# A change to a kernel

A Trainium2 kernel in Tile. Each change is traced through the code before it is run; then its result is given, and at the end why.

## The kernel

This version passes the check below. Lines that stand in the diff are not repeated here, as marked.

~~~python
from contextlib import ExitStack
from itertools import chain
import concourse.bass as bass
import concourse.tile as tile
from concourse import mybir
from concourse._compat import with_exitstack
# ... lines 7 to 12 stand in the diff
PSUM = bass.MemoryType.PSUM
DRAM = bass.MemoryType.DRAM
P = 128
C = 256
KC = C // P
L = 1024
HL = 512
NG = 16
HEADS, DH = 4, 32
INNER = HEADS * DH
NJ = L // P
DI = 512
ND = DI // P
# ... lines 26 to 31 stand in the diff
    ("b_out", KC), ("b_ff2", KC), ("g1", KC), ("beta1", KC), ("g2", KC), ("beta2", KC),
    ("b_ff1", 1), ("conv_b", ND), ("dt_b", ND), ("D", ND),
    ("conv_w", ND * CONV), ("rel_h", KC * 32), ("rel_w", KC * 32), ("A_log", ND * NS),
):
    _COLS[_name] = (_n, _w)
    _n += _w
NV = _n
@with_exitstack
def attention_then_scan_kernel(
    ctx: ExitStack,
    tc: tile.TileContext,
    x: bass.AP,
    pos: bass.AP,
    w_qk: bass.AP,
    w_v: bass.AP,
    w_out: bass.AP,
    w_ff1: bass.AP,
    w_ff2: bass.AP,
    w_gate: bass.AP,
    w_in: bass.AP,
    w_x: bass.AP,
    w_dt: bass.AP,
    w_o: bass.AP,
    gate_bias: bass.AP,
    vecs: bass.AP,
    out: bass.AP,
):
    nc = tc.nc
    B = x.shape[0]
# ... lines 61 to 121 stand in the diff
        return wide.tile([P, L + 2 + CONV], F32, name=name, tag="wide")[:, :n]
    def hwork(name):
# ... lines 124 to 211 stand in the diff
                    nc.tensor.matmul(
# ... lines 213 to 223 stand in the diff
                    nc.tensor.matmul(
# ... lines 225 to 258 stand in the diff
                        i = hf * (NJ // 2) + c
# ... lines 260 to 342 stand in the diff
                for k in range(KC):
                    nc.tensor.matmul(
# ... lines 345 to 367 stand in the diff
                for d in range(ND):
                    nc.tensor.matmul(
# ... lines 370 to 496 stand in the diff
    import numpy as np
    import concourse.bacc as bacc
    from concourse.bass_utils import run_bass_kernel_spmd
    a0 = {k[8:]: np.asarray(v) for k, v in inputs.items() if k.startswith("L0_conv_")}
    a1 = {k[8:]: np.asarray(v) for k, v in inputs.items() if k.startswith("L1_conv_")}
    x = np.asarray(inputs["x"])
    B = x.shape[0]
    def by_part(v, k):
        return v.reshape(k, P, -1).transpose(1, 0, 2).reshape(P, -1)
    qkv = a0["w_qkv"].reshape(C, 3, HEADS, DH)
    parts = {
        "b_out": by_part(a0["b_out"], KC), "b_ff2": by_part(a0["b_ff2"], KC),
        "g1": by_part(a0["g1"], KC), "beta1": by_part(a0["beta1"], KC),
        "g2": by_part(a0["g2"], KC), "beta2": by_part(a0["beta2"], KC),
        "b_ff1": by_part(a0["b_ff1"], 1),
        "conv_b": by_part(a1["conv_b"], ND), "dt_b": by_part(a1["dt_proj_b"], ND),
        "D": by_part(a1["D"], ND), "conv_w": by_part(a1["conv_w"], ND),
        "rel_h": by_part(a1["rel_h"], KC), "rel_w": by_part(a1["rel_w"], KC),
        "A_log": by_part(a1["A_log"], ND),
    }
    arrays = {
        "x": x.reshape(B, C, L),
        "pos": a0["pos_embedding"][0].T,
        "w_qk": qkv[:, :2].transpose(0, 2, 1, 3).reshape(C, 2 * INNER),
        "w_v": qkv[:, 2].reshape(C, INNER),
        "w_out": a0["w_out"],
        "w_ff1": a0["w_ff1"],
        "w_ff2": a0["w_ff2"],
        "w_gate": a1["gate_w"].transpose(1, 2, 0),
        "w_in": a1["in_proj_w"].T,
        "w_x": a1["x_proj_w"].T,
        "w_dt": a1["dt_proj_w"].T,
        "w_o": a1["out_proj_w"].T,
        "gate_bias": a1["gate_b"][None],
        "vecs": np.concatenate([parts[n] for n in _COLS], axis=1),
    }
    arrays = {f"in_{k}_dram": np.ascontiguousarray(v) for k, v in arrays.items()}
    nc = bacc.Bacc("TRN2", target_bir_lowering=False, num_devices=1)
    args = [
        nc.dram_tensor(k, v.shape, mybir.dt.from_np(v.dtype), kind="ExternalInput").ap()
        for k, v in arrays.items()
    ]
    args.append(nc.dram_tensor("out_0_dram", (B, C, L), F32, kind="ExternalOutput").ap())
    with tile.TileContext(nc) as tc:
        attention_then_scan_kernel(tc, *args)
    r = run_bass_kernel_spmd(nc, [arrays], core_ids=[0])
    return r.results[0]["out_0_dram"].reshape(x.shape)
~~~

## The check

Each version is built for the chip and then run in the instruction-level simulator with its race detector on. The run must end, and the outputs must be finite and agree with the reference within bounds. A version can fail by a data race, a semaphore race, a deadlock, NaN or inf, wrong values, a read of memory that it has not written, or a refusal by the build. The simulator fills memory that was never written with NaN and refuses most reads of bytes that still belong to an earlier tile. Tile gives a tile its slot at its first write; tiles of one tag take their slots in the order in which the code first writes them, while other ready work may be reordered; a deadlock over slots is found when the kernel is built.

## Change 1, to the kernel above

~~~diff
--- before.py
+++ after.py
@@ -7,6 +7,7 @@
 from concourse.bass import ds, ts
 from concourse.masks import make_identity
 F32 = mybir.dt.float32
+BF16 = mybir.dt.bfloat16
 AF = mybir.ActivationFunctionType
 ALU = mybir.AluOpType
 AX = mybir.AxisListType
@@ -26,6 +27,10 @@
 NS = 64
 RANK = 16
 CONV = 4
+TB = 256
+NT = L // TB
+SLOTS = 32
+UNITS = ND * NT * 2 * 8
 _COLS = {}
 _n = 0
 for _name, _w in (
@@ -61,61 +66,21 @@
     def pool(name, bufs, **kw):
         return ctx.enter_context(tc.tile_pool(name=name, bufs=bufs, **kw))
     const = pool("const", 1)
-    xres = pool("xres", 2)
-    xpads = pool("xpads", 2)
-    wide = pool("wide", 10)
-    upool = pool("upool", 2 * ND)
-    dtp = pool("dtp", 1)
-    dels = pool("dels", 2)
+    wts = pool("wts", 1)
+    wide = pool("wide", 8)
     half = pool("half", 4)
-    ptp = pool("ptp", 3)
+    pcp = pool("pcp", 2)
+    ptp = pool("ptp", 4)
     small = pool("small", 2)
-    scan = pool("scan", 2)
-    bcd = pool("bcd", 2, space=DRAM)
-    mm = pool("mm", 3, space=PSUM)
+    dutp = pool("dutp", 5)
+    blk = pool("blk", 2)
+    hst = pool("hst", 1)
+    dram = pool("dram", 2, space=DRAM)
+    dram1 = pool("dram1", 1, space=DRAM)
+    aps = pool("aps", 4, space=PSUM)
+    yps = pool("yps", 1, space=PSUM)
     accp = pool("accp", 1, space=PSUM)
-    yps = pool("yps", 1, space=PSUM)
-    vec = const.tile([P, NV], F32, name="vec")
-    nc.sync.dma_start(vec, vecs)
-    def col(name, i=0, n=1):
-        o, w = _COLS[name]
-        assert i + n <= w
-        return vec[:, o + i : o + i + n]
-    def weight(name, src, k):
-        t = const.tile([P, k, src.shape[-1]], F32, name=name)
-        nc.sync.dma_start(t, src.rearrange("(k p) e -> p k e", p=P))
-        return t
-    wqk_s = weight("wqk_s", w_qk, KC)
-    wv_s = weight("wv_s", w_v, KC)
-    wout_s = weight("wout_s", w_out, 1)
-    wff1_s = weight("wff1_s", w_ff1, KC)
-    wff2_s = weight("wff2_s", w_ff2, 1)
-    win_s = weight("win_s", w_in, KC)
-    wx_s = weight("wx_s", w_x, ND)
-    wo_s = weight("wo_s", w_o, ND)
-    wg_s = const.tile([P, KC, 3, C], F32, name="wg_s")
-    nc.sync.dma_start(wg_s, w_gate.rearrange("(k p) t o -> p k t o", p=P))
-    wdt_s = const.tile([RANK, DI], F32, name="wdt_s")
-    nc.sync.dma_start(wdt_s, w_dt)
-    gate_b = const.tile([P, HL], F32, name="gate_b")
-    for q in range(2):
-        nc.sync.dma_start(gate_b[:, ts(q, C)], gate_bias.partition_broadcast(P))
-    ident = const.tile([P, P], F32, name="ident")
-    make_identity(nc, ident)
-    fold = const.tile([P, 2, P], F32, name="fold")
-    nc.vector.memset(fold, 0.0)
-    for i in range(2):
-        for j in range(2):
-            nc.vector.tensor_copy(
-                fold[ts(j, 64), i, ts(i, 64)], ident[ts(j, 64), ts(j, 64)]
-            )
-    avg = const.tile([P, P], F32, name="avg")
-    nc.vector.memset(avg, 1.0 / C)
-    eps = const.tile([P, 1], F32, name="eps")
-    nc.vector.memset(eps, 1e-5)
-    a_neg = const.tile([P, ND * NS], F32, name="a_neg")
-    nc.scalar.activation(a_neg, col("A_log", 0, ND * NS), AF.Exp)
-    nc.vector.tensor_scalar(a_neg, a_neg, -1.0, None, ALU.mult)
+    mm = pool("mm", 2, space=PSUM)
     def psum(name, dims=P):
         return mm.tile([P, HL], F32, name=name, tag="mm")[:dims]
     def work(name, n=L):
@@ -124,88 +89,178 @@
         return half.tile([P, HL], F32, name=name, tag="half")
     def hs(h):
         return ts(h, HL)
+    vec = const.tile([P, NV], F32, name="vec")
+    nc.sync.dma_start(vec, vecs)
+    def col(name, i=0, n=1):
+        o, w = _COLS[name]
+        assert i + n <= w
+        return vec[:, o + i : o + i + n]
+    gate_b = const.tile([P, HL], F32, name="gate_b")
+    for q in range(2):
+        nc.sync.dma_start(gate_b[:, ts(q, C)], gate_bias.partition_broadcast(P))
+    ident = const.tile([P, P], F32, name="ident")
+    make_identity(nc, ident)
+    avg = const.tile([P, P], F32, name="avg")
+    nc.vector.memset(avg, 1.0 / C)
+    eps = const.tile([P, 1], F32, name="eps")
+    nc.vector.memset(eps, 1e-5)
+    cwh = const.tile([P, ND * CONV], F32, name="cwh")
+    nc.vector.tensor_scalar(cwh, col("conv_w", 0, ND * CONV), 0.5, None, ALU.mult)
+    cbh = const.tile([P, ND], F32, name="cbh")
+    nc.vector.tensor_scalar(cbh, col("conv_b", 0, ND), 0.5, None, ALU.mult)
+    a_neg = work("a_neg", ND * NS)
+    nc.scalar.activation(a_neg, col("A_log", 0, ND * NS), AF.Exp)
+    nc.vector.tensor_scalar(a_neg, a_neg, -1.0, None, ALU.mult)
+    acol = const.tile([P, DI // 2], F32, name="acol")
+    for k in range(ND):
+        ps = psum("acol_ps")
+        for j in range(2):
+            nc.tensor.matmul(
+                ps[ts(j, NS), :64], a_neg[:, ts(k, NS)], ident[:, j:P:2], start=True, stop=True
+            )
+        nc.scalar.copy(acol[:, ts(k, 64)], ps[:, :64])
+    pick = const.tile([96, 16, 2, NS], BF16, name="pick")
+    for p in range(3):
+        r = ts(p, 32)
+        v = ident[r, r].rearrange("p (i j) -> p i j", j=2)
+        nc.vector.tensor_copy(pick[r], v.unsqueeze(3).to_broadcast([32, 16, 2, NS]))
+    par = const.tile([P, 2], F32, name="par")
+    turn = const.tile([P, 32], F32, name="turn")
+    grid = ident.rearrange("p (g r) -> p g r", g=4)
+    for j in range(2):
+        nc.vector.tensor_reduce(par[:, j : j + 1], grid[:, :, j:16:2], AX.XY, ALU.add)
+    nc.vector.tensor_tensor(
+        turn.rearrange("p (g c) -> p g c", g=4), grid[:, :, 0:16:2], grid[:, :, 1:16:2], ALU.add
+    )
+    rel = dram1.tile([C, L], F32, name="rel", tag="rel")
+    for k in range(KC):
+        t = work("rel_s").rearrange("p (i j) -> p i j", j=32)
+        rh = col("rel_h", 32 * k, 32).unsqueeze(1).to_broadcast([P, 32, 32])
+        rw = col("rel_w", 32 * k, 32).unsqueeze(2).to_broadcast([P, 32, 32])
+        nc.vector.tensor_copy(t, rh)
+        nc.vector.tensor_tensor(t, t, rw, ALU.add)
+        nc.sync.dma_start(rel[ts(k, P), :], t)
+    def weights(*specs):
+        w = wts.tile([P, 4672], F32, name="w", tag="w")
+        at, views = 0, []
+        for src, k in specs:
+            n = src.shape[-1]
+            if k == 0:
+                v = w[: src.shape[0], at : at + n]
+                nc.sync.dma_start(v, src)
+                at += n
+            else:
+                v = w[:, at : at + k * n].rearrange("p (k e) -> p k e", k=k)
+                nc.sync.dma_start(v, src.rearrange("(k p) e -> p k e", p=P))
+                at += k * n
+            views.append(v)
+        return views
     def grouped(ap):
         return ap.rearrange("p (h g t) -> p h g t", g=NG, t=2)
     def over_group(s):
         return s.unsqueeze(1).unsqueeze(3).to_broadcast([P, L // (2 * NG), NG, 2])
     def group_norm(src, dst):
-        def mean_of(parts, name):
-            s = small.tile([P, KC, NG], F32, name=f"{name}_s", tag=f"{name}_s")
-            for k in range(KC):
-                view = parts[k].rearrange("p (h g t) -> p g h t", g=NG, t=2)
-                nc.vector.tensor_reduce(s[:, k, :], view, AX.XY, ALU.add)
+        def sum_of(part, s, k):
+            view = part.rearrange("p (h g t) -> p g h t", g=NG, t=2)
+            nc.vector.tensor_reduce(s[:, k, :], view, AX.XY, ALU.add)
+        def mean_of(s, name):
             m = psum(f"{name}_ps")[:, :NG]
             for k in range(KC):
                 nc.tensor.matmul(m, avg, s[:, k, :], start=(k == 0), stop=(k == KC - 1))
             return m
         per = C / (C * L / NG)
-        m = mean_of(src, "gn_m")
-        mean = small.tile([P, NG], F32, name="gn_mean", tag="gn_mean")
-        nc.vector.tensor_scalar(mean, m, per, None, ALU.mult)
-        yield
-        sq = []
+        s = small.tile([P, KC, NG], F32, name="gn_s", tag="gn_s")
         for k in range(KC):
-            nc.vector.tensor_tensor(
-                grouped(dst[k]), grouped(src[k]), over_group(mean), ALU.subtract
-            )
+            sum_of(src[k], s, k)
+            yield
+        m = mean_of(s, "gn_m")
+        yield
+        nc.vector.tensor_scalar(m, m, per, None, ALU.mult)
+        s = small.tile([P, KC, NG], F32, name="gn_q", tag="gn_s")
+        for k in range(KC):
+            nc.vector.tensor_tensor(grouped(dst[k]), grouped(src[k]), over_group(m), ALU.subtract)
+            yield
             q = work("gn_sq")
             nc.scalar.activation(q, dst[k], AF.Square)
-            sq.append(q)
-            yield
-        v = mean_of(sq, "gn_v")
-        rstd = small.tile([P, NG], F32, name="gn_rstd", tag="gn_rstd")
-        nc.scalar.activation(rstd, v, AF.Ln, bias=eps, scale=per)
-        nc.scalar.activation(rstd, rstd, AF.Exp, scale=-0.5)
+            yield
+            sum_of(q, s, k)
+            yield
+        v = mean_of(s, "gn_v")
+        yield
+        nc.scalar.activation(v, v, AF.Ln, bias=eps, scale=per)
+        nc.scalar.activation(v, v, AF.Exp, scale=-0.5)
         yield
         for k in range(KC):
-            nc.vector.tensor_tensor(
-                grouped(dst[k]), grouped(dst[k]), over_group(rstd), ALU.mult
-            )
+            nc.vector.tensor_tensor(grouped(dst[k]), grouped(dst[k]), over_group(v), ALU.mult)
             yield
     def layer_norm(src, dst, g, b):
+        vs = []
         for h in range(2):
             m = psum("ln_m")
             for k in range(KC):
                 nc.tensor.matmul(m, avg, src[k][:, hs(h)], start=(k == 0), stop=(k == KC - 1))
-            v = psum("ln_v")
+            yield
+            qs = []
             for k in range(KC):
                 d = dst[k][:, hs(h)]
                 nc.vector.tensor_tensor(d, src[k][:, hs(h)], m, ALU.subtract)
+            yield
+            for k in range(KC):
                 q = hwork("ln_sq")
-                nc.scalar.activation(q, d, AF.Square)
-                nc.tensor.matmul(v, avg, q, start=(k == 0), stop=(k == KC - 1))
-            r = hwork("ln_r")
-            nc.scalar.activation(r, v, AF.Ln, bias=eps)
-            nc.scalar.activation(r, r, AF.Exp, scale=-0.5)
-            yield
+                nc.scalar.activation(q, dst[k][:, hs(h)], AF.Square)
+                qs.append(q)
+            yield
+            v = psum("ln_v")
+            for k in range(KC):
+                nc.tensor.matmul(v, avg, qs[k], start=(k == 0), stop=(k == KC - 1))
+            vs.append(v)
+            yield
+        for v in vs:
+            nc.scalar.activation(v, v, AF.Ln, bias=eps)
+        for v in vs:
+            nc.scalar.activation(v, v, AF.Exp, scale=-0.5)
+        yield
+        for h in range(2):
             for k in range(KC):
                 d = dst[k][:, hs(h)]
-                nc.vector.scalar_tensor_tensor(d, d, col(g, k), r, ALU.mult, ALU.mult)
-                nc.vector.tensor_scalar(d, d, col(b, k), None, ALU.add)
+                nc.vector.tensor_tensor(d, d, vs[h], ALU.mult)
+            yield
+        for h in range(2):
+            for k in range(KC):
+                d = dst[k][:, hs(h)]
+                nc.scalar.activation(d, d, AF.Identity, bias=col(b, k), scale=col(g, k))
             yield
     state = [dict() for _ in range(B)]
+    def load_x(b, src):
+        xs = []
+        for k in range(KC):
+            t = work("xs")
+            nc.sync.dma_start(t, src[ts(k, P), :])
+            xs.append(t)
+        return xs
+    def store(dst, tiles):
+        for k, t in enumerate(tiles):
+            nc.sync.dma_start(dst[ts(k, P), :], t)
     def attention_layer(b):
-        X = xres.tile([P, KC, L], F32, name="X", tag="X")
-        state[b]["X"] = X
-        nc.gpsimd.dma_start(X, x[b].rearrange("(k p) l -> p k l", p=P))
-        tok = []
-        for k in range(KC):
-            t = work("tok")
-            nc.gpsimd.dma_start(t, pos[ts(k, P), :])
-            tok.append(t)
-        yield
-        xs = [X[:, k, :] for k in range(KC)]
+        wqk_s, wv_s, wout_s, wff1_s, wff2_s = weights(
+            (w_qk, KC), (w_v, KC), (w_out, 1), (w_ff1, KC), (w_ff2, 1)
+        )
+        xs = load_x(b, x[b])
+        tok = load_x(b, pos)
+        yield
         gn = [work("gn") for _ in range(KC)]
         yield from group_norm(xs, gn)
         for k in range(KC):
             nc.vector.tensor_tensor(tok[k], tok[k], gn[k], ALU.add)
-        yield
+            yield
+        kept = dram.tile([C, L], F32, name="kept", tag="kept")
+        store(kept, tok)
         xn = [work("xn") for _ in range(KC)]
         yield from layer_norm(tok, xn, "g1", "beta1")
         vv = []
         for g in range(2):
             t = work("vv").rearrange("p (j h e) -> p j h e", j=NJ // 2, h=HEADS)
-            nc.gpsimd.memset(t[:, :, :, DH:], 1.0)
+            nc.vector.memset(t[:, :, :, DH:], 1.0)
             ps = psum("v_ps").rearrange("p (j e) -> p j e", j=NJ // 2)
             for j in range(NJ // 2):
                 for k in range(KC):
@@ -213,11 +268,13 @@
                         ps[:, j, :], xn[k][:, ts(g * (NJ // 2) + j, P)], wv_s[:, k, :],
                         start=(k == 0), stop=(k == KC - 1),
                     )
+            yield
             nc.scalar.copy(t[:, :, :, :DH], ps.rearrange("p j (h d) -> p j h d", h=HEADS))
             vv.append(t)
-            yield
         def query_key(pair):
             qa, ka = work("qa"), work("ka")
+            for e in range(2):
+                nc.vector.memset(ka[2 * DH * e + DH : 2 * DH * e + DH + 1], 1.0)
             for hf in range(2):
                 ps = psum("qk_ps")
                 for k in range(KC):
@@ -225,34 +282,40 @@
                         ps, wqk_s[:, k, ts(pair, P)], xn[k][:, hs(hf)],
                         start=(k == 0), stop=(k == KC - 1),
                     )
+                yield
                 for e in range(2):
                     o = 2 * DH * e
                     nc.scalar.activation(
                         qa[o : o + DH, hs(hf)], ps[o : o + DH], AF.Copy, scale=DH**-0.5
                     )
                     nc.scalar.copy(ka[o : o + DH, hs(hf)], ps[o + DH : o + 2 * DH])
-            for e in range(2):
-                nc.gpsimd.memset(ka[2 * DH * e + DH : 2 * DH * e + DH + 1], 1.0)
+            yield
             return qa, ka
         ao = sums = None
         for pair in range(HEADS // 2):
-            qa, ka = query_key(pair)
-            yield
+            qa, ka = yield from query_key(pair)
             mx = small.tile([P, 2, NJ, 2], F32, name="mx", tag="mx")
+            waiting = []
+            def maxima():
+                for s, e, c, hf in waiting:
+                    nc.vector.tensor_reduce(mx[:, e, c, hf : hf + 1], s, AX.X, ALU.max)
+                waiting.clear()
             for c in range(NJ):
                 for hf in range(2):
+                    maxima()
                     for e in range(2):
                         r = ds(2 * DH * e, DH)
                         s = psum("s_ps")
-                        nc.tensor.matmul(
-                            s, qa[r, ts(c, P)], ka[r, hs(hf)], start=True, stop=True
-                        )
-                        nc.vector.tensor_reduce(mx[:, e, c, hf : hf + 1], s, AX.X, ALU.max)
+                        nc.tensor.matmul(s, qa[r, ts(c, P)], ka[r, hs(hf)], start=True, stop=True)
+                        waiting.append((s, e, c, hf))
                     yield
+            maxima()
             neg = small.tile([P, 2, NJ], F32, name="neg", tag="neg")
             nc.vector.tensor_reduce(neg, mx, AX.X, ALU.max, negate=True)
+            yield
             for e in range(2):
                 o = 2 * DH * e + DH
+                rows = []
                 for hf in range(2):
                     row = psum("row_ps", 1)
                     for c in range(NJ // 2):
@@ -260,83 +323,154 @@
                         nc.tensor.matmul(
                             row[:, ts(c, P)], neg[:, e, i : i + 1], ident, start=True, stop=True
                         )
-                    nc.scalar.copy(qa[o : o + 1, hs(hf)], row)
-            yield
+                    rows.append(row)
+                yield
+                for hf in range(2):
+                    nc.scalar.copy(qa[o : o + 1, hs(hf)], rows[hf])
+                yield
             if pair == 0:
                 ao, sums = work("ao"), work("sums")
             for hf in range(2):
                 av = accp.tile([P, HL], F32, name="av", tag="av")
-                for j in range(NJ):
-                    pts = []
-                    for e in range(2):
-                        r = ds(2 * DH * e, DH + 1)
-                        s = psum("st_ps")
-                        nc.tensor.matmul(
-                            s, ka[r, ts(j, P)], qa[r, hs(hf)], start=True, stop=True
-                        )
-                        pt = ptp.tile([P, HL], F32, name="pt", tag="pt")
-                        nc.scalar.activation(pt, s, AF.Exp)
-                        pts.append(pt)
+                pts = []
+                def values(j):
                     for e in range(2):
                         nc.tensor.matmul(
                             av[ts(e, 2 * DH)],
                             vv[j // (NJ // 2)][:, j % (NJ // 2), 2 * pair + e, :], pts[e],
                             start=(j == 0), stop=(j == NJ - 1),
                         )
+                    pts.clear()
+                for j in range(NJ):
+                    if pts:
+                        values(j - 1)
+                    for e in range(2):
+                        r = ds(2 * DH * e, DH + 1)
+                        s = psum("st_ps")
+                        nc.tensor.matmul(s, ka[r, ts(j, P)], qa[r, hs(hf)], start=True, stop=True)
+                        pt = ptp.tile([P, HL], F32, name="pt", tag="pt")
+                        nc.scalar.activation(pt, s, AF.Exp)
+                        pts.append(pt)
                     yield
+                values(NJ - 1)
+                yield
                 for e in range(2):
                     h, o = 2 * pair + e, 2 * DH * e
                     nc.scalar.copy(ao[ts(h, DH), hs(hf)], av[o : o + DH])
                     nc.scalar.copy(sums[ts(h, DH), hs(hf)], av[o + DH : o + 2 * DH])
-            yield
+                yield
+        tok = load_x(b, kept)
         for hf in range(2):
             nc.vector.reciprocal(sums[:, hs(hf)], sums[:, hs(hf)])
+            yield
             nc.vector.tensor_tensor(ao[:, hs(hf)], ao[:, hs(hf)], sums[:, hs(hf)], ALU.mult)
+            yield
+        for hf in range(2):
+            outs = []
             for k in range(KC):
                 ps = psum("o_ps")
                 nc.tensor.matmul(ps, wout_s[:, 0, ts(k, P)], ao[:, hs(hf)], start=True, stop=True)
+                outs.append(ps)
+            yield
+            for k in range(KC):
                 t = tok[k][:, hs(hf)]
-                nc.vector.scalar_tensor_tensor(t, ps, col("b_out", k), t, ALU.add, ALU.add)
-            yield
+                nc.vector.scalar_tensor_tensor(t, outs[k], col("b_out", k), t, ALU.add, ALU.add)
+            yield
+        xs = load_x(b, x[b])
         xn = [work("xn2") for _ in range(KC)]
         yield from layer_norm(tok, xn, "g2", "beta2")
         for k in range(KC):
-            nc.gpsimd.tensor_tensor(xs[k], xs[k], tok[k], ALU.add)
+            nc.vector.tensor_tensor(xs[k], xs[k], tok[k], ALU.add)
+            yield
         hdn = work("hdn")
+        f1 = []
         for hf in range(2):
             ps = psum("f1_ps")
             for k in range(KC):
                 nc.tensor.matmul(
                     ps, wff1_s[:, k, :], xn[k][:, hs(hf)], start=(k == 0), stop=(k == KC - 1)
                 )
-            nc.scalar.activation(hdn[:, hs(hf)], ps, AF.Gelu, bias=col("b_ff1"))
+            f1.append(ps)
+            yield
         for hf in range(2):
+            nc.scalar.activation(hdn[:, hs(hf)], f1[hf], AF.Gelu, bias=col("b_ff1"))
+        yield
+        for hf in range(2):
+            outs = []
             for k in range(KC):
                 ps = psum("f2_ps")
                 nc.tensor.matmul(ps, wff2_s[:, 0, ts(k, P)], hdn[:, hs(hf)], start=True, stop=True)
+                outs.append(ps)
+            yield
+            for k in range(KC):
                 t = xs[k][:, hs(hf)]
-                nc.vector.scalar_tensor_tensor(t, ps, col("b_ff2", k), t, ALU.add, ALU.add)
-            yield
+                nc.vector.scalar_tensor_tensor(t, outs[k], col("b_ff2", k), t, ALU.add, ALU.add)
+            yield
+        state[b]["xs"] = xs
+        xr = dram.tile([C, L], F32, name="xr", tag="xr")
+        state[b]["xr"] = xr
+        store(xr, xs)
     def scan_inputs(b):
-        X = state[b]["X"]
-        xp = xpads.tile([P, KC, L + 2], F32, name="xp", tag="xp")
-        state[b]["xp"] = xp
-        nc.gpsimd.memset(xp[:, :, 0:1], 0.0)
-        nc.gpsimd.memset(xp[:, :, L + 1 : L + 2], 0.0)
-        body = [xp[:, k, 1 : L + 1] for k in range(KC)]
-        yield from group_norm([X[:, k, :] for k in range(KC)], body)
+        st = state[b]
+        wx_s, win_s, wdt_s, wg_s = weights(
+            (w_x, ND), (w_in, KC), (w_dt, 0), (w_gate.rearrange("c t o -> c (t o)"), KC)
+        )
+        wg_s = wg_s.rearrange("p k (t o) -> p k t o", t=3)
+        xs = st.pop("xs")
+        xp = [work("xp", L + 2) for _ in range(KC)]
+        body = [t[:, 1 : L + 1] for t in xp]
+        for t in xp:
+            nc.vector.memset(t[:, 0:1], 0.0)
+            nc.vector.memset(t[:, L + 1 : L + 2], 0.0)
+        yield from group_norm(xs, body)
+        del xs
+        rels = load_x(b, rel)
+        yield
+        yield
         for k in range(KC):
-            v = body[k].rearrange("p (i j) -> p i j", j=32)
-            rh = col("rel_h", 32 * k, 32).unsqueeze(1).to_broadcast([P, 32, 32])
-            rw = col("rel_w", 32 * k, 32).unsqueeze(2).to_broadcast([P, 32, 32])
-            nc.vector.tensor_tensor(v, v, rh, ALU.add)
-            nc.vector.tensor_tensor(v, v, rw, ALU.add)
-            yield
+            nc.vector.tensor_tensor(body[k], body[k], rels[k], ALU.add)
+            yield
+        del rels
+        zs = dram.tile([DI, L], F32, name="zs", tag="zs")
+        for d in range(ND):
+            z = work("z")
+            for hf in range(2):
+                ps = psum("z_ps")
+                for k in range(KC):
+                    nc.tensor.matmul(
+                        ps, win_s[:, k, ds(DI + d * P, P)], body[k][:, hs(hf)],
+                        start=(k == 0), stop=(k == KC - 1),
+                    )
+                yield
+                t = hwork("z_t")
+                nc.scalar.activation(t, ps, AF.Tanh, scale=0.5)
+                yield
+                nc.vector.scalar_tensor_tensor(z[:, hs(hf)], t, 1.0, ps, ALU.add, ALU.mult)
+            nc.sync.dma_start(zs[ts(d, P), :], z)
+        gs = dram.tile([C, L], F32, name="gs", tag="gs")
+        for o in range(KC):
+            g = work("g")
+            for hf in range(2):
+                ps = psum("g_ps")
+                for q in range(2):
+                    first = o * HL + hf * 2 + q
+                    for i in range(3 * KC):
+                        k, t = divmod(i, 3)
+                        nc.tensor.matmul(
+                            ps[:, ts(q, C)], xp[k][:, ds(first + t, P, 4)], wg_s[:, k, t, :],
+                            start=(i == 0), stop=(i == 3 * KC - 1),
+                        )
+                    yield
+                nc.vector.tensor_tensor(ps, ps, gate_b, ALU.add)
+                yield
+                nc.scalar.activation(g[:, hs(hf)], ps, AF.Tanh, scale=0.5)
+            nc.sync.dma_start(gs[ts(o, P), :], g)
         us = []
+        ud = dram.tile([DI, L], F32, name="ud", tag="ud")
         for d in range(ND):
             up = work("up", L + CONV - 1)
-            nc.gpsimd.memset(up[:, : CONV - 1], 0.0)
-            u = upool.tile([P, L], F32, name="u", tag="u")
+            nc.vector.memset(up[:, : CONV - 1], 0.0)
+            u = work("u")
             last = d * CONV + CONV - 1
             for hf in range(2):
                 ps = psum("u_ps")
@@ -345,23 +479,27 @@
                         ps, win_s[:, k, ts(d, P)], body[k][:, hs(hf)],
                         start=(k == 0), stop=(k == KC - 1),
                     )
+                yield
                 nc.scalar.copy(up[:, ds(CONV - 1 + hf * HL, HL)], ps)
                 nc.scalar.activation(
                     u[:, hs(hf)], ps, AF.Identity,
-                    bias=col("conv_b", d), scale=col("conv_w", last),
+                    bias=cbh[:, d : d + 1], scale=cwh[:, last : last + 1],
                 )
-            yield
+                yield
             for t in range(CONV - 1):
+                i = d * CONV + t
                 nc.vector.scalar_tensor_tensor(
-                    u, up[:, t : t + L], col("conv_w", d * CONV + t), u, ALU.mult, ALU.add
+                    u, up[:, t : t + L], cwh[:, i : i + 1], u, ALU.mult, ALU.add
                 )
+                yield
+            nc.scalar.activation(up[:, :L], u, AF.Tanh)
+            yield
+            nc.vector.scalar_tensor_tensor(u, up[:, :L], 1.0, u, ALU.add, ALU.mult)
             us.append(u)
             yield
-        for u in us:
-            nc.scalar.activation(u, u, AF.Silu)
-        yield
-        dt = dtp.tile([RANK, L], F32, name="dt", tag="dt")
-        bc = work("bc")
+            nc.sync.dma_start(ud[ts(d, P), :], u)
+        del xp, body
+        dt, bc = work("dt"), work("bc")
         for hf in range(2):
             for dst, lo, n in ((dt, 0, RANK), (bc, RANK, 2 * NS)):
                 ps = psum("x_ps", n)
@@ -370,127 +508,271 @@
                         ps, wx_s[:, d, lo : lo + n], us[d][:, hs(hf)],
                         start=(d == 0), stop=(d == ND - 1),
                     )
-                nc.scalar.copy(dst[:, hs(hf)], ps)
-            yield
-        rows = bcd.tile([2 * NS, L], F32, name="rows", tag="rows")
-        nc.gpsimd.dma_start(rows, bc)
-        state[b].update(us=us, dt=dt, rows=rows)
-        yield
-    def deltas(b, d):
-        delta = dels.tile([P, L], F32, name="delta", tag="delta", bufs=1)
-        for hf in range(2):
-            ps = psum("d_ps")
-            nc.tensor.matmul(
-                ps, wdt_s[:, ts(d, P)], state[b]["dt"][:, hs(hf)], start=True, stop=True
-            )
-            o = delta[:, hs(hf)]
-            e, s, l = hwork("sp_e"), hwork("sp_s"), hwork("sp_l")
-            nc.scalar.activation(e, ps, AF.Abs, bias=col("dt_b", d))
-            nc.scalar.activation(e, e, AF.Exp, scale=-1.0)
-            nc.vector.tensor_scalar(s, e, 1.0, None, ALU.add)
-            nc.scalar.activation(l, s, AF.Ln)
-            nc.vector.scalar_tensor_tensor(e, s, 1.0, e, ALU.subtract, ALU.subtract)
-            nc.vector.tensor_tensor(l, l, e, ALU.subtract)
-            nc.scalar.activation(o, ps, AF.Relu, bias=col("dt_b", d))
-            nc.vector.tensor_tensor(o, o, l, ALU.add)
-        du = dels.tile([P, L], F32, name="du", tag="du", bufs=1)
-        nc.vector.tensor_tensor(du, delta, state[b]["us"][d], ALU.mult)
-        return delta, du
-    def scan_layer(b, side):
-        us, rows = state[b]["us"], state[b]["rows"]
+                yield
+                nc.scalar.copy(dst[:n, hs(hf)], ps)
+        rows = dram.tile([2 * NS, L], F32, name="rows", tag="rows")
+        yield
+        nc.sync.dma_start(rows, bc)
+        dps = dram.tile([ND * 3 * P, L], BF16, name="dps", tag="dps")
+        dus = dram.tile([ND * NT * P, TB], F32, name="dus", tag="dus")
+        dpv = dps.rearrange("(k p q) t -> k q p t", p=3, q=P)
+        duv = dus.rearrange("(k t h m r) c -> k h r m t c", k=ND, t=NT, h=2, r=4)
         for d in range(ND):
-            delta, du = deltas(b, d)
-            y4 = [yps.tile([P, 2, HL], F32, name="y", tag=f"y{i}") for i in range(2)]
-            hhs = []
-            for n in range(NS):
-                bt = scan.tile([P, L], F32, name="bt", tag="bt")
-                ct = scan.tile([P, L], F32, name="ct", tag="ct")
-                nc.sync.dma_start(bt, rows[n : n + 1].partition_broadcast(P))
-                nc.sync.dma_start(ct, rows[NS + n : NS + n + 1].partition_broadcast(P))
-                da = scan.tile([P, L], F32, name="da", tag="da")
-                at = d * NS + n
-                nc.scalar.activation(da, delta, AF.Exp, scale=a_neg[:, at : at + 1])
-                hh = scan.tile([P, L], F32, name="hh", tag="hh", bufs=4)
-                nc.vector.tensor_tensor(hh, du, bt, ALU.mult)
-                nc.vector.tensor_tensor_scan(hh, da, hh, 0.0, ALU.mult, ALU.add)
-                nc.vector.tensor_tensor(hh, hh, ct, ALU.mult)
-                hhs.append(hh)
-                if n % 2 == 0:
-                    continue
-                for hf in range(2):
-                    for j in range(2):
-                        for i in range(2):
-                            nc.tensor.matmul(
-                                y4[i][ts(j, 64), hf, :], ident[ts(i, 64), ts(i, 64)],
-                                hhs[j][ts(i, 64), hs(hf)],
-                                start=(n == 1), stop=(n == NS - 1),
-                            )
-                hhs = []
-                next(side, None)
+            delta = work("delta")
+            pss = []
             for hf in range(2):
-                y = psum("y_ps")
-                for i in range(2):
-                    t = hwork("yq")
-                    nc.scalar.copy(t, y4[i][:, hf, :])
-                    nc.tensor.matmul(y, fold[:, i, :], t, start=(i == 0), stop=(i == 1))
-                u = us[d][:, hs(hf)]
-                nc.vector.scalar_tensor_tensor(u, u, col("D", d), y, ALU.mult, ALU.add)
+                ps = psum("d_ps")
+                nc.tensor.matmul(ps, wdt_s[:, ts(d, P)], dt[:RANK, hs(hf)], start=True, stop=True)
+                pss.append(ps)
+            yield
+            es = [hwork("sp_e") for _ in range(2)]
+            for e, ps in zip(es, pss):
+                nc.scalar.activation(e, ps, AF.Abs, bias=col("dt_b", d))
+                nc.scalar.activation(e, e, AF.Exp, scale=-1.0)
+                nc.scalar.activation(ps, ps, AF.Relu, bias=col("dt_b", d))
+            yield
+            ss = [hwork("sp_s") for _ in range(2)]
+            for s, e in zip(ss, es):
+                nc.vector.tensor_scalar(s, e, 1.0, None, ALU.add)
+                nc.vector.scalar_tensor_tensor(e, s, 1.0, e, ALU.subtract, ALU.subtract)
+            yield
+            for s in ss:
+                nc.scalar.activation(s, s, AF.Ln)
+            yield
             for hf in range(2):
-                ps = psum("z_ps")
-                for k in range(KC):
-                    nc.tensor.matmul(
-                        ps, win_s[:, k, ds(DI + d * P, P)],
-                        state[b]["xp"][:, k, ds(1 + hf * HL, HL)],
-                        start=(k == 0), stop=(k == KC - 1),
+                nc.vector.tensor_tensor(ss[hf], ss[hf], es[hf], ALU.subtract)
+                nc.vector.tensor_tensor(delta[:, hs(hf)], ss[hf], pss[hf], ALU.add)
+                yield
+            del es, ss, pss
+            du = work("du")
+            nc.vector.tensor_tensor(du, delta, us[d], ALU.mult)
+            yield
+            for hh in range(2):
+                for r in range(4):
+                    at = 64 * hh + 16 * r
+                    nc.sync.dma_start(
+                        duv[d, hh, r], du[at : at + 16].rearrange("m (t c) -> m t c", t=NT)
                     )
-                z = hwork("z")
-                nc.scalar.activation(z, ps, AF.Silu)
-                u = us[d][:, hs(hf)]
-                nc.vector.tensor_tensor(u, u, z, ALU.mult)
+            for hf in range(2):
+                pc = pcp.tile([P, 3, HL], BF16, name="pc", tag="pc")
+                o = delta[:, hs(hf)]
+                nc.scalar.copy(pc[:, 0, :], o)
+                yield
+                nc.vector.tensor_tensor(o, o, pc[:, 0, :], ALU.subtract)
+                yield
+                nc.scalar.copy(pc[:, 1, :], o)
+                yield
+                nc.vector.tensor_tensor(pc[:, 2, :], o, pc[:, 1, :], ALU.subtract)
+                yield
+                nc.sync.dma_start(dpv[d][:, :, hs(hf)], pc)
+        st.update(zs=zs, gs=gs, ud=ud, rows=rows, dps=dps, dus=dus)
+        st["ys"] = dram.tile([DI, L], F32, name="ys", tag="ys")
+        yield
     def gate_and_store(b):
         st = state[b]
+        (wo_s,) = weights((w_o, ND))
+        ys = []
+        for d in range(ND):
+            t = work("y")
+            nc.sync.dma_start(t, st["ys"][ts(d, P), :])
+            ys.append(t)
+        gs, xs = load_x(b, st["gs"]), load_x(b, st["xr"])
+        yield
+        yield
         for o in range(KC):
             for hf in range(2):
-                ps = psum("g_ps")
-                for q in range(2):
-                    first = o * HL + hf * 2 + q
-                    for i in range(3 * KC):
-                        k, t = divmod(i, 3)
-                        nc.tensor.matmul(
-                            ps[:, ts(q, C)], st["xp"][:, k, ds(first + t, P, 4)], wg_s[:, k, t, :],
-                            start=(i == 0), stop=(i == 3 * KC - 1),
-                        )
-                g = hwork("g")
-                nc.vector.tensor_tensor(g, ps, gate_b, ALU.add)
-                nc.scalar.activation(g, g, AF.Sigmoid)
                 ps = psum("m_ps")
                 for q in range(2):
                     first = o * HL + hf * 2 + q
                     for d in range(ND):
                         nc.tensor.matmul(
-                            ps[:, ts(q, C)], st["us"][d][:, ds(first, P, 4)], wo_s[:, d, :],
+                            ps[:, ts(q, C)], ys[d][:, ds(first, P, 4)], wo_s[:, d, :],
                             start=(d == 0), stop=(d == ND - 1),
                         )
-                nc.vector.tensor_tensor(g, g, ps, ALU.mult)
-                t = st["X"][:, o, hs(hf)]
-                nc.gpsimd.tensor_tensor(t, t, g, ALU.add)
-                yield
-            nc.gpsimd.dma_start(out[b, ts(o, P), :], st["X"][:, o, :])
+                    yield
+                g = gs[o][:, hs(hf)]
+                nc.vector.scalar_tensor_tensor(g, g, 1.0, ps, ALU.add, ALU.mult)
+                t = xs[o][:, hs(hf)]
+                nc.vector.scalar_tensor_tensor(t, g, 0.25, t, ALU.mult, ALU.add)
+                yield
+            nc.sync.dma_start(out[b, ts(o, P), :], xs[o])
         st.clear()
+    units = [
+        (b, k, t, h, i)
+        for b in range(B) for k in range(ND) for t in range(NT) for h in range(2) for i in range(8)
+    ]
+    blocks, loaded, decays = {}, {}, {}
+    now = {}
+    def load(n):
+        b, k, t, h, i = units[n]
+        st = state[b]
+        if (h, i) == (0, 0):
+            pieces = blk.tile([96, ND, TB], BF16, name="pieces", tag="pieces")
+            for p in range(3):
+                nc.sync.dma_start(
+                    pieces[ts(p, 32)],
+                    st["dps"][ds((3 * k + p) * P, P), ts(t, TB)].rearrange("(r q) t -> q r t", q=32),
+                )
+            bt = blk.tile([P, TB], F32, name="bt", tag="bt")
+            ct = blk.tile([P, TB], F32, name="ct", tag="ct")
+            for j in range(2):
+                nc.sync.dma_start(bt[ts(j, NS)], st["rows"][:NS, ts(t, TB)])
+                nc.sync.dma_start(ct[ts(j, NS)], st["rows"][NS:, ts(t, TB)])
+            blocks[b, k, t] = {"pieces": pieces, "bt": bt, "ct": ct}
+        if (h, i) == (1, 4):
+            u = blk.tile([P, TB], F32, name="u_y", tag="u_y")
+            z = blk.tile([P, TB], F32, name="z_y", tag="z_y")
+            nc.sync.dma_start(u, st["ud"][ts(k, P), ts(t, TB)])
+            nc.sync.dma_start(z, st["zs"][ts(k, P), ts(t, TB)])
+            blocks[b, k, t].update(u=u, z=z)
+        du = dutp.tile([P, 4, TB], F32, name="dub", tag="dub")
+        src = st["dus"].rearrange(
+            "(k t h i j r) c -> k t h i j (r c)", k=ND, t=NT, h=2, i=8, j=2
+        )[k, t, h, i]
+        for j in range(2):
+            nc.sync.dma_start(
+                du[ts(j, NS)].rearrange("p r c -> p (r c)"), src[j : j + 1].partition_broadcast(NS)
+            )
+        loaded[n] = du
+    def inputs(n):
+        b, k, t, h, i = units[n]
+        bt = blocks[b, k, t]["bt"].unsqueeze(1).to_broadcast([P, 2, TB])
+        for r in range(2):
+            v = loaded[n][:, ts(r, 2), :]
+            nc.gpsimd.tensor_tensor(v, v, bt, ALU.mult)
+    def decay(n):
+        b, k, t, h, i = units[n]
+        pieces = blocks[b, k, t]["pieces"]
+        decays[n] = []
+        for r in range(2):
+            a = aps.tile([P, 2, TB], F32, name="a", tag="a")
+            for e in range(2):
+                w = pick[:, 8 * e + i].rearrange("p j n -> p (j n)")
+                nc.tensor.matmul(a[:, e, :], w, pieces[:, 2 * h + r, :], start=True, stop=True)
+            decays[n].append(a)
+        for r in range(2):
+            for e in range(2):
+                q = 64 * k + 32 * h + 16 * r + 8 * e + i
+                a = decays[n][r][:, e, :]
+                nc.scalar.activation(a, a, AF.Exp, scale=acol[:, q : q + 1])
+    def scan(n):
+        b, k, t, h, i = units[n]
+        if (t, i) == (0, 0):
+            now["h", h] = hst.tile([P, SLOTS, TB], F32, name=f"h{h}", tag=f"h{h}")
+        hbuf = now["h", h]
+        for r in range(2):
+            for e in range(2):
+                s = 16 * r + 8 * e + i
+                hh = hbuf[:, s, :]
+                first = hbuf[:, s, TB - 1 : TB] if t else 0.0
+                nc.vector.tensor_tensor_scan(
+                    hh, decays[n][r][:, e, :], loaded[n][:, 2 * r + e, :], first, ALU.mult, ALU.add
+                )
+        del decays[n], loaded[n]
+    def spread_c(b, k, t):
+        if (k, t) == (0, 0):
+            now["cd"] = hst.tile([P, TB // 8, P], F32, name="cd", tag="cd")
+            nc.gpsimd.memset(now["cd"], 0.0)
+        cd = now["cd"]
+        ct = blocks[b, k, t]["ct"].rearrange("p (a c) -> p a c", c=8)
+        for j in range(2):
+            nc.scalar.copy(cd[ts(j, NS), :, j : j + 127 : 18], ct[ts(j, NS)])
+    def outputs(b, k, t, h):
+        if (t, h) == (0, 0):
+            now["yb"] = yps.tile([P, HL], F32, name="yb", tag="yb")
+            nc.vector.memset(now["yb"][:, :TB], 0.0)
+        cd, yb, hbuf = now["cd"], now["yb"], now["h", h]
+        def sums(s):
+            for c in range(8):
+                for g in range(4):
+                    at = 32 * s + 8 * g + c
+                    nc.tensor.matmul(
+                        yb[32 * g : 32 * g + 16, ts(s, SLOTS)],
+                        cd[:, at // 8, ts(at % 8, 16)], hbuf[:, :, at],
+                        start=(c == 0), stop=(c == 7),
+                    )
+        for s in range(5):
+            sums(s)
+            yield
+        sums(5)
+        sums(6)
+        yield
+        sums(7)
+        y2 = blk.tile([P, 2 * TB], F32, name="y2", tag="y2")
+        for j in range(2):
+            nc.scalar.activation(
+                y2[:, j : 2 * TB : 2], yb[:, :TB], AF.Identity, scale=par[:, j : j + 1]
+            )
+        yield
+        own = ts(h, 64)
+        for s in range(8):
+            nc.tensor.matmul(
+                yb[own, ds(TB + 32 * s, 32)], y2[:, ts(s, 64)], turn, start=True, stop=True
+            )
+        yield
+        u, z = blocks[b, k, t]["u"], blocks[b, k, t]["z"]
+        nc.vector.scalar_tensor_tensor(
+            u[own], u[own], col("D", k)[own], yb[own, TB:], ALU.mult, ALU.add
+        )
+        if h == 1:
+            nc.vector.tensor_tensor(u, u, z, ALU.mult)
+            nc.sync.dma_start(state[b]["ys"][ts(k, P), ts(t, TB)], u)
+            del blocks[b, k, t]
     def prepare(b):
         return chain(attention_layer(b), scan_inputs(b))
-    for _ in prepare(0):
+    def pause(n):
+        for _ in range(n):
+            yield
+    steps = sum(1 for _ in prepare(0))
+    AHEAD = 4
+    for n in range(AHEAD):
+        load(n)
+    for n in range(2):
+        inputs(n)
+        decay(n)
+    running = []
+    side, left = iter(()), 0.0
+    for n, (b, k, t, h, i) in enumerate(units):
+        at = n % UNITS
+        if at == 0:
+            parts, total = [], 0
+            if b > 0:
+                parts.append(gate_and_store(b - 1))
+                total += 14
+            if b + 1 < B:
+                parts.append(prepare(b + 1))
+                total += steps
+            side = chain(*parts)
+            rate, due = total / (UNITS - 22), 0.0
+        if n + AHEAD < len(units):
+            if at == UNITS - AHEAD:
+                for _ in side:
+                    pass
+            load(n + AHEAD)
+        if n + 2 < len(units):
+            inputs(n + 2)
+        for g in list(running):
+            if next(g, g) is g:
+                running.remove(g)
+        if i == 0 and n > 0:
+            g = outputs(*units[n - 1][:4])
+            next(g)
+            running.append(g)
+        if (h, i) == (0, 7):
+            spread_c(b, k, t)
+        if at >= 12:
+            due += rate
+            while due >= 1.0:
+                next(side, None)
+                due -= 1.0
+        scan(n)
+        if n + 2 < len(units):
+            decay(n + 2)
+    for g in running:
+        for _ in g:
+            pass
+    for _ in outputs(*units[-1][:4]):
         pass
-    for b in range(B):
-        parts = []
-        if b > 0:
-            parts.append(gate_and_store(b - 1))
-        if b + 1 < B:
-            parts.append(prepare(b + 1))
-        side = chain(*parts)
-        scan_layer(b, side)
-        for _ in side:
-            pass
     for _ in gate_and_store(B - 1):
         pass
 def kernel(**inputs):
~~~

### Trace

1. The diff, hunk by hunk.
 - Constants: `BF16`, `TB=256`, `NT=4`, `SLOTS=32`, `UNITS=ND*NT*2*8=256`.
 - Pools: `wts` 1, `wide` 8, `dutp` 5, `blk` 2, `hst` 1. PSUM: `aps` 4, `yps` 1, `accp` 1, `mm` 2. DRAM tags in `dram` and `dram1`.
 - New constants `acol`, `pick`, `par`, `turn`, `rel`; weights packed into `w`.
 - `group_norm`, `layer_norm` and attention get more yields and reload `tok`/`xs` from DRAM.
 - `scan_inputs` spills z, gates, u, delta pieces and du to DRAM.
 - The scan is rebuilt as 256 units per batch, with `outputs`, and a `side` generator paced by `rate`.

2. Space. `aps` tile is 2*256*4 = 2048 B, one bank; 4+1+1+2 = 8 banks. SBUF in KiB: constants about 10.5, `wts` 18.3, `wide` 8*4120 B = 32.2, `half` 8, `pcp` 6, `ptp` 8, `dutp` 20, `blk` 16, `hst` 32+32+16 = 80. That is about 199, against about 208 usable as the Trainium skill's SBUF page states. It fits. The scan weights are 576+2048+512+1536 = 4672, exactly `w`.

3. `wide` slots. Group norm: xs 2, tok 2, gn 2, sq 1 = 7. Pair 0: xn 2, vv 2, qa, ka, ao, sums = 8; pair 1's qa and ka take the freed two. The reload of `tok` follows the death of `xn`. In `scan_inputs` the peak is xp 2, us 4, up 2 = 8. Later us 4, dt, delta, du = 7, with room for the next delta. `gate_and_store` takes ys 4, gs 2, xs 2 = 8. Does any first write wait on a later reader? Each freed tile's last reader precedes the new write in code.

4. `mm` with two slots. `layer_norm`: m0, v0, then m1 in m0's freed slot, v1 in m1's. Slots come from a free pool, so v0 staying alive does not block. Maxima hold two and are reduced before the next two. `pss` and `outs` hold two each. No cycle appears.

5. Scan indices. Writing: du channel `64*hh+16*r+m` goes to row (k,t,h,m,r); reading splits m into (i,j), so `loaded[n][:, 2r+e]` is channel 64h+32r+16e+2i+j. `pick[:, 8e+i]` selects q = 16e+2i+j and `pieces[:, 2h+r]` supplies 32(2h+r)+q: same channel. `acol` column 64k+32h+16r+8e+i holds channel 2m+j with m = 32h+16r+8e+i. All agree.

6. Output transposition. `cd` columns `j : j+127 : 18` are 16c+2c+j, so row 32g+2c+j of `yb` gets time 32s+8g+c. `par` keeps parity j, `turn` maps to time 8g+c, and `y2` column 64s+2*slot+j gives channel 64h+2*slot+j. Rows 16 to 31 of each quadrant come from the memset, `nc.vector.memset(now["yb"][:, :TB], 0.0)`. The interleaved groups g lie in different quadrants; the PSUM page makes the zero region bank by quadrant, so the starts at c=0 do not disturb each other.

7. Lifetimes. `aps`: units n+1 and n+2 hold four after scan(n). `dutp`: n to n+4 is five. `outputs` started at (t,1,0) issues its last sums at (t,1,6), before scan of t+1 overwrites h0; `cd` is rewritten at (0,7) after the other half's sums end at (0,6). The `u_y` tile is loaded at n=(t,1,0), read at (t+1,0,0) and (t+1,1,0); two buffers suffice. Carry `hbuf[:, s, TB-1:TB]` is written by the preceding block. These places hold.

8. Operands. GpSimd multiplies only SBUF tiles. Vector ops take one PSUM tensor each: `decays` with `loaded`, `ps` with `gate_b`, `pss` with `ss`. PSUM writes by Scalar and Vector are fp32. The bf16 pieces go to SBUF, and matmul output is fp32. Scaling: u is silu from halved weights; z and the gate carry factors 2 and 2, undone by 0.25.

9. Does the paced `side` always finish? Run `gate_and_store`: two yields after the loads, then for each of 4 (o,hf) two yields in the q loop and one after the add: 2+4*3 = 14. The final `nc.sync.dma_start(out[b, ts(o, P), :], xs[o])` for o=1 comes after the 14th yield, so it needs a 15th `next`.

10. Count the nexts in the last batch, b=B-1>0. `parts` holds only `gate_and_store(B-2)`, total 14, `rate = 14/(256-22) = 14/234`. `due` grows for at = 12 to 255, 244 times: 244*14/234 = 14.6. That makes 14 nexts, not 15.

11. Is there a drain? `for _ in side: pass` stands under `if n + AHEAD < len(units)`. In the last batch at=252 means n+4 = len(units), so the condition is false. In an earlier batch it is true, and the drain runs. After the loop only `running`, the last `outputs` and `gate_and_store(B - 1)` are drained; `side` is never touched again. The generator is abandoned at its 14th yield.

12. Consequence. For B of at least 2, `out[B-2, 128:256, :]` is never stored, though its `xs[1]` is computed. No other line writes those rows. The simulator fills unwritten memory with NaN, so the output holds NaN there. For B=1 `side` is empty and this does not arise. The value of B is not printed; the batch pipelining in both versions points to more than one.

13. Middle batches: the drain at at=252 runs before `load(n + AHEAD)` touches `state[b+1]`, so the next batch's inputs are issued first. The previous batch's last `ys` store is issued at at=8, before `side` starts at 12. Those are sound.

14. Weighing. Slots, banks, indices and operands close by the lines quoted. The certain fault, given two or more batches, is the missing fifteenth step: half the channels of the next-to-last batch stay unwritten on every schedule. It should build and run to the end, then show NaN in the output; finite wrong values would appear only if the output buffer started as zeros. Forecast: failure by NaN.

Verdict before the run: it produces NaN or inf (chance of passing: 13 in 100).

### Result

The version produced NaN or inf.

~~~text
output 0 (16, 256, 32, 32): relative error nan (under 2e-2 is asked for); farthest at (14, 128, 0, 0): nan for -2.4657113552093506; 131072 of 4194304 elements are not finite
~~~

## Trying a fix

Steps 9 to 11 found this fault. The output has 16 batches, so B-2 is 14; `farthest at (14, 128, 0, 0)` opens the missing half, and 131072 elements are 128 channels of 1024. The last batch's `side` needs a drain after the unit loop.

~~~diff
--- before.py
+++ after.py
@@ -769,4 +769,6 @@
         if n + 2 < len(units):
             decay(n + 2)
+    for _ in side:
+        pass
     for g in running:
         for _ in g:
~~~

The added loop resumes `gate_and_store(14)` past its 14th yield and issues the one missing store of `xs[1]`, whatever `rate` gives. It makes no new tile and runs before `gate_and_store(B - 1)` asks for `wide` slots. The count of 131072 equals that half exactly, so no other element was NaN or inf. The remaining risk is a finite error that the first message hid. Chance of passing: 93 in 100.

The patched version passed the check.

The run confirms that the drain after the unit loop supplies the missing store; the patched version was not run on a chip. The patch cures the fault. It gives up nothing of the change, since only the store that stands after the 14th yield is issued behind the loop. The same cure could be made by taking the existing drain out of `if n + AHEAD < len(units):`, or by counting 15 in `total`.

## Why change 1 failed

The deciding rule is Python's own and no fact of the chip: a generator runs the code after its last yield only on a further `next`. Before the change, `for _ in side:` followed every `scan_layer`, so the count of yields never mattered. A chip would be harmed too: the store is absent from the program, so those rows keep whatever the buffer held (not run).

The trace in hindsight. Steps 9 to 11 decided it, and they hold. Recounted among others: 4672 columns in `w`, about 199 KiB of SBUF, five `dub` tiles alive, the last `sums` at i = 6, and the `ys` store at `at` 8; all agree. Step 12 rested on an unprinted batch count, which the result supplies as 16. The result also closes step 14's doubt about finite wrong values for those rows. The patched version keeps the slot, bank and index scheme that steps 3 to 8 accepted, and it passes.

To carry over. When a change paces a side generator by a rate, count its yields, plus one if code stands after the last yield, and compare that with the calls the last outer trip really makes. Where the calls may fall short, check that a drain is reached on that trip too.
